# A change to a kernel

A Trainium2 kernel in raw Bass. Each change is traced through the code before it is run; then its result is given, and at the end why.

## The inputs

The reference program's inputs, by name, type and shape:

~~~text
L0_attn_x: float32 [16, 512, 256]
L0_attn_time_mix_k: float32 [1, 1, 256]
L0_attn_time_mix_v: float32 [1, 1, 256]
L0_attn_time_mix_r: float32 [1, 1, 256]
L0_attn_time_decay: float32 [16, 16]
L0_attn_time_first: float32 [16, 16]
L0_attn_Wk: float32 [256, 256]
L0_attn_Wv: float32 [256, 256]
L0_attn_Wr: float32 [256, 256]
L0_attn_Wo: float32 [256, 256]
L0_attn_ln_g: float32 [256]
L0_attn_ln_b: float32 [256]
L0_ffn_gate_weight: float32 [8, 256]
L0_ffn_w_gate: float32 [8, 128, 256]
L0_ffn_w_up: float32 [8, 128, 256]
L0_ffn_w_down: float32 [8, 256, 128]
L0_ffn_ws_gate: float32 [256, 256]
L0_ffn_ws_up: float32 [256, 256]
L0_ffn_ws_down: float32 [256, 256]
~~~

## The kernel

This version passes the check below. Parts that the changes do not touch are left out, as marked.

~~~python
from contextlib import ExitStack
import concourse.bass as bass
from concourse import mybir
F32 = mybir.dt.float32
F16 = mybir.dt.float16
U32 = mybir.dt.uint32
I32 = mybir.dt.int32
ALU = mybir.AluOpType
ACT = mybir.ActivationFunctionType
AX = mybir.AxisListType
P = 128
EPS = 1e-5
TOPK = 2
# ... lines 14 to 16 left out
NSEQ, T, C = 16, 512, 256
NE, NSH = 8, 2
NCH = NSH + NE
KC, NT = C // P, T // P
# ... lines 21 to 23 left out
PER = NSEQ // GROUPS
BLOCKS = PER * T * TOPK // P + NE
QUADS = BLOCKS // 4
assert BLOCKS % 4 == 0
REGION = PER * T + P
X_ROWS = NE * REGION + P
Y_ROWS = BLOCKS * P
MIX_K, MIX_V, MIX_R, DECAY, FIRST, LN_G, LN_B = range(7)
# ... lines 32 to 37 stand in the diff
    return s // PER
class Plan:
# ... lines 40 to 45 stand in the diff
        self.not_before[name, key] = not_before
        self.after[name, key] = [a for a in after if a is not None]
        self.urgency[name, key] = urgency
    def run(self, takes, frees, follows):
        n_free = {"bank": N_BANKS, "out": N_OUT, "xt": N_XT, "xq": N_XQ, "rows": N_ROWS, "hid": N_HID, "y": N_Y,
                  "norm": 1, "got0": 1, "got1": 1}
        free = {kind: [(-1.0, b, None) for b in range(n)] for kind, n in n_free.items()}
        has, had = {}, {}
        order = {e: [] for e in self.engines}
        line = {}
        turn = {}
        over, busy = {}, {e: 0.0 for e in order}
        left = {k: len(a) for k, a in self.after.items()}
        users = {}
        for k, a in self.after.items():
            for b in a:
                users.setdefault(b, []).append(k)
        ready = {e: [] for e in order}
        for k, n in left.items():
            if n == 0:
                ready[self.tasks[k][0]].append(k)
        events = [(at, None) for at in {0.0, *self.not_before.values()}]
        now, pair = 0.0, None
        while events:
            events.sort(key=lambda e: e[0])
            now = events[0][0]
            while events and events[0][0] <= now:
                _, k = events.pop(0)
                if k is None:
                    continue
                over[k] = now
                for taker, kind, b in frees(k):
                    free[kind].append((now, has[taker, kind][b], (taker, b)))
                for u in users.get(k, ()):
# ... lines 80 to 82 left out
            for e in order:
                if busy[e] > now:
                    continue
                best = None
                for k in ready[e]:
                    if self.not_before[k] > now:
                        continue
                    stream = follows(k)
                    if stream and stream[1] is not None:
                        if stream[1] not in turn.get(stream[0], {}):
                            continue
                        n = turn[stream[0]][stream[1]]
                        if line.get((k[0], stream[0]), 0) != n:
                            continue
                        if k[0] in self.BEHIND and line.get((self.BEHIND[k[0]], stream[0]), 0) < n:
                            continue
                    if any(len(free[kind]) < n for kind, n in takes(k)):
                        continue
                    if k[0] == "gate_up" and pair not in (None, k[1]):
                        continue
                    if best is None or self.urgency[k] < self.urgency[best]:
                        best = k
                if best is None:
                    continue
                k = best
                ready[e].remove(k)
                if k[0] == "gate_up":
                    pair = (*k[1][:3], k[1][3] + 1) if k[1][0] == "S" and k[1][3] + 1 < NSH else None
                for kind, n in takes(k):
                    free[kind].sort(key=lambda f: f[0])
                    got = [free[kind].pop(0) for _ in range(n)]
                    has[k, kind] = [b for _, b, _ in got]
                    had[k, kind] = [old for _, _, old in got]
                stream = follows(k)
                if stream:
                    if stream[1] is None:
                        mine = turn.setdefault(stream[0], {})
                        mine[stream[2]] = len(mine)
                    else:
                        line[k[0], stream[0]] = line.get((k[0], stream[0]), 0) + 1
# ... lines 123 to 128 stand in the diff
        missing = [k for k in self.tasks if k not in over]
        assert not missing, missing[:20]
        return order, has, had, turn, max(over.values())
def schedule():
    plan = Plan()
# ... lines 134 to 145 stand in the diff
    b_at = {s: t_at[s] + B_LAG for s in range(NSEQ)}
    add("act", "w_hi", (0, 0), 0.3, -9, lag=14.0)
    add("dve", "w_lo", (0, 0), 0.3, -9, [("w_hi", (0, 0))])
    last_split = 0
    for i, at in ((1, 2.0), (2, 24.0), (3, 40.0)):
        add("act", "w_hi", (i, 0), 2.6, at, [("w_hi", (last_split, 0))])
        add("dve", "w_lo", (i, 0), 3.2, at, [("w_hi", (i, 0)), ("w_lo", (last_split, 0))])
        last_split = i
    add("act", "w_hi", (4, 0), 1.5, 60, [("w_hi", (3, 0))])
    add("dve", "w_lo", (4, 0), 1.8, 60, [("w_hi", (4, 0)), ("w_lo", (3, 0))])
    add("pe", "o_bias", (), 0.9, 62, [("w_hi", (4, 0))])
    add("act", "o_bias_out", (), 0.4, 63, [("o_bias", ())])
    add("dve", "o_scale", (), 0.7, 63, [("o_bias", ()), ("w_lo", (4, 0))])
    add("pe", "o_mean", (), 0.9, 64, [("o_scale", ())])
    add("dve", "o_center", (), 0.9, 65, [("o_mean", ())])
    add("act", "w_hi", (5, 0), 0.6, 66, [("o_center", ())])
    add("dve", "w_lo", (5, 0), 0.7, 67, [("w_hi", (5, 0))])
# ... lines 163 to 197 stand in the diff
        add("pe", "total", (f, g), 0.1, at - 20, [("choose", rows[-1])])
        add("dve", "table", (f, g), 2.0, at - 19, [("total", (f, g))])
# ... lines 200 to 220 stand in the diff
        if s < PER:
            add("sp", "load", (s,), 0.6, -20 + s, lag=4.0 + 3 * s)
        else:
            add("sp", "load", (s,), 0.6, at - 12, [("load", (s - 1,)), ("w_lo", (3, 0)) if s >= 2 * PER else None],
                lag=4.0)
        moments("1", s, at, [("load", (s,))])
        rows_of("A", s, "1", at)
# ... lines 228 to 236 stand in the diff
        for j in range(6):
            old = [("mix_hi", (s, j - N_MIX)), ("mix_lo", (s, j - N_MIX))] if j >= N_MIX else []
            prev = [("mix", (s, j - 1))] if j else []
            add("dve", "mix", (s, j), 0.77, at + 12 + j, [("diff", (s,))] + old + prev)
# ... lines 241 to 247 stand in the diff
                [("kv_proj", (s, m)), back("scan_turn", s), back("o_lo", s)])
# ... lines 249 to 266 stand in the diff
        gathered("B", s, b_at[(group_of(s) + 1) * PER - 1] + 100 + 12 * (s % PER))
        add("sp", "store", (s,), 0.6, at + 200, [("combine", ("B", s, h)) for h in range(HALVES)])
    for g in range(GROUPS):
        experts("A", g, t_at[g * PER] - E_LEAD, 5.0)
        experts("B", g, b_at[(g + 1) * PER - 1] + EB_LAG, 5.0)
    uses = {"turn2": 2, "kv_proj": 2, "r_proj": 2, "scan_turn": 2, "out_proj": 2, "router": 1, "rank": 1,
            "total": 1, "table_turn": 1, "o_bias": 1, "o_mean": 1, "gate_up": 2}
    def takes(k):
        name, key = k
        if name == "down":
            return (("out", 2),) if key[0] == "E" or key[3] == 0 else ()
        if name in uses:
            return (("bank", uses[name]),)
        if name == "norm" and key[0] != "2":
            return (("norm", 1),)
        if name == "gather":
            return ((f"got{key[2]}", 1),)
        return {"turn_rows": (("xt", 1),), "fetch": (("xq", 1),), "row_hi": (("rows", 1),),
                "silu": (("hid", 1),), "evac": (("y", 1),)}.get(name, ())
    done_of = {}
    def frees(k):
        name, key = k
        out = []
        def gone(taker, kind, b, count=1):
            done_of[taker, kind, b] = done_of.get((taker, kind, b), 0) + 1
            if done_of[taker, kind, b] == count:
                out.append((taker, kind, b))
        if name == "silu":
            gone(("gate_up", key), "bank", 0)
        elif name == "gated":
            gone(("gate_up", key), "bank", 1)
        elif name == "mix_in":
            gone(("turn2", key[:1]), "bank", key[1])
        elif name == "k_copy":
            gone(("kv_proj", key), "bank", 0)
        elif name == "kv":
            gone(("kv_proj", key), "bank", 1)
        elif name == "r_copy":
            gone(("r_proj", key[:1]), "bank", key[1])
        elif name in ("stats_o", "out_resid", "evac", "resid"):
            taker = {"stats_o": ("scan_turn", key), "out_resid": ("out_proj", key), "evac": ("down", key),
                     "resid": ("down", ("S", *key, 0))}[name]
            for b in range(2):
                gone(taker, "out" if name in ("evac", "resid") else "bank", b)
        elif name in ("top2", "places", "table", "table_out", "o_scale", "o_center"):
            taker = {"top2": "router", "places": "rank", "table": "total", "table_out": "table_turn",
                     "o_scale": "o_bias", "o_center": "o_mean"}[name]
            gone((taker, key), "bank", 0)
        if name == "row_lo":
            gone(("norm", ("1" if key[0] == "A" else "3", key[1])), "norm", 0)
        elif name == "scatter":
            gone(("row_hi", key[:2]), "rows", 0, NT)
        elif name == "gate_up" and key[0] == "E":
            gone(("fetch", key[1:]), "xq", 0)
        elif name == "down":
            gone(("silu", key), "hid", 0)
        elif name == "combine":
            gone(("gather", key), f"got{key[2]}", 0)
        elif name == "y_store":
            gone(("evac", ("E", *key)), "y", 0)
        if (name == "gate_up" and key[0] == "S") or name == "router":
            gone(("turn_rows", key[1:3] if name == "gate_up" else key), "xt", 0, NSH + 1)
        return out
    def follows(k):
        name, key = k
        if name == "norm" and key[0] != "2":
            return "rows", None, ("A" if key[0] == "1" else "B", key[1])
        if name in ("row_hi", "row_lo", "turn_rows", "router", "top2", "route_exp", "choose", "rank",
                    "weights", "places"):
            return "rows", key
        if name == "gate_up":
            return "chunks", None, key
        if name in ("silu", "gated", "hidden_hi", "hidden_lo", "down"):
            return "chunks", key
# ... lines 341 to 349 stand in the diff
        for name, key in tasks:
            seen[name] = nth[name, key] = seen.get(name, 0) + 1
    def val(name, *key, per=1, part=None):
        return (nth[name, key] - 1) * per + (per if part is None else part + 1)
    chunks = list(streams["chunks"])
    chunk_no = {key: i for i, key in enumerate(chunks)}
    quads = list(streams["quads"])
    quad_no = {key: n for n, key in enumerate(quads)}
    assert quads == [key[1:] for key in chunks if key[0] == "E"]
    row_sets = list(streams["rows"])
    row_no = {fs: n for n, fs in enumerate(row_sets)}
    got_by = [[key for name, key in order["pool"] if name == "gather" and key[2] == h] for h in range(HALVES)]
    with ExitStack() as ctx:
        def sb(name, shape, dt=F32):
            return ctx.enter_context(nc.sbuf_tensor(name, shape, dt))
        def sem(name):
            return ctx.enter_context(nc.semaphore(name))
        ps = ctx.enter_context(nc.psum_tensor("ps", [P, 8, 512], F32))
        w_hi = [sb(f"w_hi{p}", [P, NCH * P], F16) for p in range(DOWN)] + [sb("wd_hi", [P, 2, NCH * P], F16)]
        w_lo = [sb(f"w_lo{p}", [P, NCH * P], F16) for p in range(DOWN)] + [sb("wd_lo", [P, 2, NCH * P], F16)]
# ... lines 370 to 396 left out
        rows = sb("rows", [P, N_ROWS, NT, 2 * C], F16)
        xt = sb("xt", [P, N_XT, 2 * KC, T], F16)
        xq = sb("xq", [P, N_XQ, 2 * KC, T], F16)
        y_sb = sb("y_sb", [P, N_Y, NT, C])
        hid = sb("hid", [P, N_HID, T])
# ... lines 402 to 404 left out
        ones = sb("ones", [P, P], F16)
        earlier = sb("earlier", [P, P], F16)
        zeros = sb("zeros", [P, 2 * C], F16)
# ... lines 408 to 418 left out
        rstd_t = {n: sb(f"rstd{n}", [P, NT]) for n in LNS}
# ... lines 420 to 438 left out
        back = sb("back", [P, PER * NT * TOPK])
# ... lines 440 to 459 left out
        scattered = [sem(f"scattered{b}") for b in range(N_ROWS)]
# ... lines 461 to 487 left out
        table_turned, table_out = sem("table_turned"), sem("table_out")
# ... lines 489 to 498 left out
        def released(name, key, b):
            if name == "gate_up":
                return (silu_done, gated_done)[b], chunk_no[key] + 1
            if name == "down":
                if key[0] == "E":
                    return evac_done, val("evac", *key, per=2, part=b)
                return resid_done, val("resid", *key[1:3], per=2, part=b)
            if name == "turn2":
                return mix_in_done, val("mix_in", *key, b)
            if name == "kv_proj":
                return (k_copied, kv_done)[b], val(("k_copy", "kv")[b], *key)
            if name == "r_proj":
                return r_copied, val("r_copy", *key, b)
            if name == "scan_turn":
                return stats_done["o"], val("stats_o", *key)
            if name == "out_proj":
                return out_resid_done, val("out_resid", *key, per=NT, part=2 * b + 1)
            if name == "router":
                return logits_out, val("top2", *key)
            if name == "rank":
                return place_done, val("places", *key)
            if name == "total":
                return table_step, val("table", *key, per=7, part=1)
            if name == "table_turn":
                return table_out, val("table_out", *key)
# ... lines 524 to 526 left out
        def bank_of(name, key, b):
            return has[(name, key), "out" if name == "down" else "bank"][b] + (N_BANKS if name == "down" else 0)
        block = ctx.enter_context(nc.Block())
        @block.sync
        def _(sp):
# ... lines 532 to 534 left out
            def load(s):
                if s >= NSEQ // 2:
                    sp.wait_ge(w_split, 4)
                if s >= 4:
                    sp.wait_ge(x_in[s % 4], 16 * (s // 4))
                sp.dma_start(acc[:, s], x_tok[s]).then_inc(x_in[s % 4], 16)
            def turn_rows(f, s):
                n = row_no[f, s]
                sp.wait_ge(row_hi_done, val("row_hi", f, s))
                sp.wait_ge(row_lo_done, val("row_lo", f, s))
                if n >= N_XT:
                    old = row_sets[n - N_XT]
                    sp.wait_ge(up_done, chunk_no["S", *old, NSH - 1] + 1)
                    sp.wait_ge(router_done, val("router", *old))
                for j in range(NT):
                    sp.dma_start_transpose(xt[:, n % N_XT, :, j * P:(j + 1) * P],
                                           rows[:, n % N_ROWS, j, :]).then_inc(xt_in[n % N_XT], 16)
            def tails(f, g):
                sp.wait_ge(table_done, val("table", f, g))
# ... lines 554 to 557 left out
                for e in range(NE):
                    sp.dma_start(to[bass.ds(at[e], P), :], zeros[:]).then_inc(tails_in, 16)
                sp.dma_start(to[NE * REGION:NE * REGION + P, :], zeros[:]).then_inc(tails_in, 16)
            def fetch(f, g, q):
                n = quad_no[f, g, q]
                if q == 0:
                    sp.wait_ge(table_out, val("table_out", f, g))
                    n_rows = row_no[f, (g + 1) * PER - 1] + 1
                    for b in range(N_ROWS):
                        sp.wait_ge(scattered[b], 16 * NT * TOPK * uses(n_rows, b, N_ROWS))
                    sp.wait_ge(tails_in, 16 * (NE + 1) * val("tails", f, g))
                at = nc.values_load_multi_w_load_instructions(
                    tab[f, g][0:1, 4 * q:4 * q + 4], engines=SP_ONLY, min_val=0, max_val=NE * REGION,
                    skip_runtime_bounds_check_because="the table is made of bounded counts")[1]
                if n >= N_XQ:
                    sp.wait_ge(up_done, chunk_no["E", *quads[n - N_XQ]] + 1)
                for i in range(4):
                    sp.dma_start_transpose(xq[:, n % N_XQ, :, i * P:(i + 1) * P],
                                           xs[f, g][bass.ds(at[i], P), :])\
                        .then_inc(xq_in[n % N_XQ], 16)
            def y_store(f, g, q):
                n = quad_no[f, g, q]
                sp.wait_ge(evac_done, val("evac", "E", f, g, q, per=2))
                sp.dma_start(ys[f, g][4 * q * P:4 * (q + 1) * P, :].rearrange("(j p) c -> p j c", p=P),
                             y_sb[:, n % N_Y]).then_inc(y_stored[n % N_Y], 16)
            def store(s):
                sp.wait_ge(combined, max(val("combine", "B", s, h) for h in range(HALVES)))
                sp.dma_start(out_tok[s], acc[:, s]).then_inc(stored, 16)
            do = {"load": load, "turn_rows": turn_rows, "tails": tails, "fetch": fetch,
                  "y_store": y_store, "store": store}
            tasks = order["sp"]
            load(0)
            sp.dma_start(r_stage[:], w_router).then_inc(router_in, 16)
            for i, (first, last) in enumerate(SPLITS):
                for c in range(first, last):
                    sp.dma_start(w_stage[:, c].rearrange("p u n -> p (u n)"), w_chunks[c]).then_inc(w_in[i], 16)
                if i + 1 < PER:
                    load(i + 1)
            sp.dma_start(a_stage, w_attn).then_inc(attn_in, 16)
# ... lines 597 to 599 left out
            sp.wait_ge(stored, 16 * NSEQ)
        @block.gpsimd
        def _(pool):
# ... lines 603 to 607 left out
            g.memset(zeros[:], 0.0).then_inc(const_set, 1)
            g.memset(ones32, 1.0 / C).then_inc(const_set, 1)
            g.memset(ones[:], 1.0).then_inc(const_set, 1)
# ... lines 611 to 614 left out
            def rstd(n, s):
# ... lines 616 to 630 left out
            def rstd_o(s):
# ... lines 632 to 635 left out
                if s > 0:
                    pool.wait_ge(out_resid_done, val("out_resid", s - 1, per=NT))
                g.tensor_tensor(rstd_t["o"][:], var_eps["o"][:], neg_half[:], ALU.pow)\
                    .then_inc(rstd_done["o"], 1)
            def route_exp(f, s):
                pool.wait_ge(max_done, val("top2", f, s))
# ... lines 642 to 645 left out
            def scatter(f, s, j):
                n = row_no[f, s]
                pool.wait_ge(pos_done, val("places", f, s))
                pool.wait_ge(row_hi_done, val("row_hi", f, s))
                pool.wait_ge(row_lo_done, val("row_lo", f, s))
                for k in range(TOPK):
                    g.indirect_dma_start(
                        out=xs[f, group_of(s)],
                        out_offset=bass.IndirectOffsetOnAxis(ap=pos[:, n % N_ROWS, j, k:k + 1], axis=0),
                        in_=rows[:, n % N_ROWS, j, :], in_offset=None)\
                        .then_inc(scattered[n % N_ROWS], 16)
            def gather(f, s, h):
                n = got_by[h].index((f, s, h))
                pool.wait_ge(y_placed, val("y_places", f, group_of(s)))
                n_quads = quad_no[f, group_of(s), QUADS - 1] + 1
                for b in range(N_Y):
                    pool.wait_ge(y_stored[b], 16 * uses(n_quads, b, N_Y))
                if n > 0:
                    pool.wait_ge(combined, val("combine", *got_by[h][n - 1]))
# ... lines 665 to 672 left out
            def bias(s):
# ... lines 674 to 678 left out
            do = {"rstd": rstd, "rstd_o": rstd_o, "route_exp": route_exp, "scatter": scatter,
                  "gather": gather, "bias": bias}
            for name, key in order["pool"]:
                do[name](*key)
        @block.tensor
        def _(pe):
            expert_cols = {}
            def bank_free(name, key, b):
                old = had[(name, key), "out" if name == "down" else "bank"][b]
                if old:
# ... lines 689 to 696 stand in the diff
                    if (f, s) == ("A", 0):
                        pe.wait_ge(w_split, 2)
                    pe.wait_ge(xt_in[n % N_XT], 64 * (n // N_XT + 1))
                    cols = slice(c * P, (c + 1) * P)
                    for b, done in ((0, gate_done), (1, up_done)):
                        bank = bank_free("gate_up", key, b)
                        for k in range(KC):
                            hi, lo = xt[:, n % N_XT, k, :], xt[:, n % N_XT, KC + k, :]
                            nc.tensor.matmul(ps[:, bank, :], w_hi[2 * k + b][:, cols], hi, start=(k == 0), stop=False)
                            nc.tensor.matmul(ps[:, bank, :], w_hi[2 * k + b][:, cols], lo, start=False, stop=False)
                            mm = nc.tensor.matmul(ps[:, bank, :], w_lo[2 * k + b][:, cols], hi, start=False,
# ... lines 708 to 710 left out
                g, q = which
                n = quad_no[f, g, q]
                if q == 0:
                    pe.wait_ge(w_split, 4)
                    pe.wait_ge(table_out, val("table_out", f, g))
                first = nc.values_load_multi_w_load_instructions(
                    tab[f, g][1:2, 4 * q:4 * q + 4], engines=[mybir.EngineType.PE], min_val=NSH * P,
# ... lines 718 to 720 left out
                for b, done in ((0, gate_done), (1, up_done)):
                    bank = bank_free("gate_up", key, b)
                    for j in range(4):
                        half = ps[:, bank, j * P:(j + 1) * P]
                        cols = bass.ds(first[j], P)
                        for k in range(KC):
                            hi = xq[:, n % N_XQ, k, j * P:(j + 1) * P]
                            lo = xq[:, n % N_XQ, KC + k, j * P:(j + 1) * P]
                            nc.tensor.matmul(half, w_hi[2 * k + b][:, cols], hi, start=(j == 0 and k == 0),
                                             stop=False, skip_group_check=True)
                            nc.tensor.matmul(half, w_hi[2 * k + b][:, cols], lo, start=False, stop=False,
                                             skip_group_check=True)
                            mm = nc.tensor.matmul(half, w_lo[2 * k + b][:, cols], hi, start=False,
                                                  stop=(j == 3 and k == KC - 1), skip_group_check=True)
                    mm.then_inc(done, 1)
# ... lines 736 to 741 stand in the diff
                last = what == "E" or which[1] == NSH - 1
                if first:
                    out = [bank_free("down", key, b) for b in range(2)]
                else:
                    out = [bank_of("down", (what, f, which[0], 0), b) for b in range(2)]
                b = i % N_HID
                for j in range(NT):
                    tok = slice(j * P, (j + 1) * P)
                    half = ps[:, out[j // 2], (j % 2) * C:(j % 2 + 1) * C].rearrange("p (h n) -> p h n", h=2)
                    cols = slice(which[1] * P, (which[1] + 1) * P) if what == "S" else bass.ds(expert_cols[key][j], P)
# ... lines 752 to 755 left out
                    mm = nc.tensor.matmul(half, hid_h[:, b, tok], w_lo[DOWN][:, :, cols], start=False,
                                          stop=(last and j % 2 == 1), skip_group_check=True)
                mm.then_inc(down_done, 1)
            def router(f, s):
# ... lines 760 to 763 left out
                bank = bank_free("router", (f, s), 0)
                for j in range(NT):
                    tok = slice(j * P, (j + 1) * P)
                    cell = ps[:, bank, j * 2 * NE:(j + 1) * 2 * NE]
                    for k in range(KC):
                        nc.tensor.matmul(cell, xt[:, n % N_XT, k, tok],
                                         r_both[:, k, :, :].rearrange("p h e -> p (h e)"),
                                         start=(j == 0 and k == 0), stop=False, skip_group_check=True)
                        mm = nc.tensor.matmul(cell[:, 0:NE], xt[:, n % N_XT, KC + k, tok], r_both[:, k, 0, :],
# ... lines 773 to 775 left out
            def rank(f, s):
                bank = bank_free("rank", (f, s), 0)
                pe.wait_ge(either_done, val("choose", f, s))
                here = ps[:, bank, 0:NT * NE].rearrange("p (j e) -> p j e", j=NT)
                mm = nc.tensor.matmul(here, earlier[:], either[:], start=True, stop=False, skip_group_check=True)
                for j in range(NT - 1):
                    mm = nc.tensor.matmul(here[:, j + 1:, :], ones[:],
                                          either[:, j:j + 1, :].to_broadcast([P, NT - 1 - j, NE]),
                                          start=False, stop=False, skip_group_check=True)
                if s % PER:
                    pe.wait_ge(carry_done, val("choose", f, s - 1))
                    mm = nc.tensor.matmul(here, ones[:],
# ... lines 788 to 790 left out
            def total(f, g):
                bank = bank_free("total", (f, g), 0)
                pe.wait_ge(carry_done, val("choose", f, (g + 1) * PER - 1))
                nc.tensor.matmul(ps[:, bank, 0:NE], ones[:], carry[f][:, 0, :], start=True, stop=True)\
                    .then_inc(total_done, 1)
            def table_turn(f, g):
                bank = bank_free("table_turn", (f, g), 0)
                pe.wait_ge(table_done, val("table", f, g))
# ... lines 799 to 804 stand in the diff
                    for j in range(NT):
                        mm = nc.tensor.transpose(ps[:, bank, j * P:(j + 1) * P],
                                                 norm2[:, j, m * P:(m + 1) * P], ident[:])
                    mm.then_inc(turned2, 1)
            def project(s, bank, which, m):
                for k in range(KC):
                    cols, j = slice(m * P, (m + 1) * P), which * KC + k
                    if m == 0:
                        pe.wait_ge(mix_hi_done, val("mix_hi", s, j))
                        pe.wait_ge(mix_lo_done, val("mix_lo", s, j))
                    nc.tensor.matmul(ps[:, bank, :], a_hi[:, which, k, cols], mix_h[:, j, :],
                                     start=(k == 0), stop=False)
                    nc.tensor.matmul(ps[:, bank, :], a_hi[:, which, k, cols], mix_l[:, j, :],
                                     start=False, stop=False)
                    mm = nc.tensor.matmul(ps[:, bank, :], a_lo[:, which, k, cols], mix_h[:, j, :],
# ... lines 820 to 831 stand in the diff
            def scan_turn(s):
                pe.wait_ge(received, s + 1)
                for b in range(2):
                    bank = bank_free("scan_turn", (s,), b)
                    for j in range(2):
                        for m in range(KC):
                            t0 = (2 * b + j) * P
                            mm = nc.tensor.transpose(ps[:, bank, j * C + m * P:j * C + (m + 1) * P],
                                                     state[:, m, t0:t0 + P], ident[:])
# ... lines 841 to 846 stand in the diff
                pe.wait_ge(o_lo_done, s + 1)
                for b in range(2):
                    for j in range(2):
                        tok = slice((2 * b + j) * P, (2 * b + j + 1) * P)
                        half = ps[:, bank[b], j * C:(j + 1) * C]
                        for k in range(KC):
# ... lines 853 to 859 left out
            def o_bias_mm():
                bank = bank_free("o_bias", (), 0)
                pe.wait_ge(attn_in, 16)
                pe.wait_ge(wide_done, 1)
                for k in range(KC):
                    mm = nc.tensor.matmul(ps[:, bank, 0:C], b_wide[:, k, :], a_stage[:, 3, k, :],
                                          start=(k == 0), stop=(k == KC - 1))
                mm.then_inc(bias_done, 1)
            def o_mean():
                bank = bank_free("o_mean", (), 0)
                pe.wait_ge(scaled_done, 1)
                for k in range(KC):
                    mm = nc.tensor.matmul(ps[:, bank, 0:C], ones32, a_stage[:, 3, k, :],
# ... lines 873 to 876 left out
            do = {"gate_up": gate_up, "down": down, "router": router, "rank": rank, "total": total,
                  "table_turn": table_turn, "turn2": turn2, "kv_proj": kv_proj, "r_proj": r_proj,
                  "scan_turn": scan_turn, "out_proj": out_proj, "o_bias": o_bias_mm, "o_mean": o_mean}
            for name, key in order["pe"]:
                do[name](*key)
        @block.scalar
        def _(act):
# ... lines 884 to 889 left out
            def split_hi(i, _):
# ... lines 891 to 911 left out
            def silu(*key):
# ... lines 913 to 916 left out
                nc.scalar.activation(hid[:, i % N_HID, :], ps[:, bank_of("gate_up", key, 0), :], ACT.Silu,
                                     scale=W_UNSCALE).then_inc(silu_done, 1)
            def hidden_hi(*key):
# ... lines 920 to 923 left out
                nc.scalar.copy(hid_h[:, i % N_HID, :], hid[:, i % N_HID, :]).then_inc(hi_done, 1)
            def evac(*key):
# ... lines 926 to 929 left out
                for b in range(2):
                    nc.scalar.copy(y_sb[:, n % N_Y, 2 * b:2 * b + 2, :].rearrange("p j c -> p (j c)"),
                                   ps[:, bank_of("down", key, b), :]).then_inc(evac_done, 1)
            def norm(n, s):
                act.wait_ge(rstd_done[n], s + 1)
                to = norm2 if n == "2" else norm32
                if n == "2" and s > 0:
                    act.wait_ge(bonus_done, val("bonus", s - 1, KC - 1))
                if n != "2" and row_no["A" if n == "1" else "B", s] > 0:
                    act.wait_ge(row_lo_done, row_no["A" if n == "1" else "B", s])
                for j in range(NT):
                    ins = nc.scalar.activation(to[:, j, :], acc[:, s, j, :], ACT.Identity,
                                               bias=shift_t[n][:, j:j + 1], scale=rstd_t[n][:, j:j + 1])
                ins.then_inc(norm_done[n], 1)
            def row_hi(f, s):
                n = row_no[f, s]
                act.wait_ge(norm_done["1" if f == "A" else "3"], s + 1)
                if n >= N_ROWS:
                    act.wait_ge(scattered[n % N_ROWS], 16 * NT * TOPK * (n // N_ROWS))
                nc.scalar.copy(rows[:, n % N_ROWS, :, 0:C], norm32[:]).then_inc(row_hi_done, 1)
            def mix_in(s, m):
# ... lines 951 to 953 left out
                nc.scalar.copy(shifted[:, m, 1:T + 1], ps[:, bank_of("turn2", (s,), m), :])\
# ... lines 955 to 960 left out
            def k_copy(s, m):
# ... lines 962 to 965 left out
                nc.scalar.activation(k_sb[:, m, :], ps[:, bank_of("kv_proj", (s, m), 0), :], ACT.Copy,
                                     scale=W_UNSCALE).then_inc(k_copied, 1)
            def r_copy(s, m):
                act.wait_ge(r_done, 2 * s + m + 1)
                act.wait_ge(mix_done, 6 * s + 6)
                nc.scalar.activation(r_sb[:, m, :], ps[:, bank_of("r_proj", (s,), m), :], ACT.Copy,
                                     scale=W_UNSCALE).then_inc(r_copied, 1)
            def o_hi(s):
# ... lines 974 to 977 left out
            def o_bias_out():
                act.wait_ge(bias_done, 1)
                nc.scalar.copy(o_bias[:], ps[:, bank_of("o_bias", (), 0), 0:C]).then_inc(bias_out, 1)
# ... lines 981 to 983 left out
            do = {"w_hi": split_hi, "silu": silu, "hidden_hi": hidden_hi, "evac": evac, "norm": norm,
                  "row_hi": row_hi, "mix_in": mix_in, "mix_hi": mix_hi, "k_copy": k_copy, "r_copy": r_copy,
                  "o_hi": o_hi, "o_bias_out": o_bias_out}
            for name, key in order["act"]:
                do[name](*key)
        @block.vector
        def _(dve):
            v = nc.vector
            def split_lo(i, _):
# ... lines 993 to 998 left out
                elif i <= len(SPLITS):
                    first, last = SPLITS[i - 1]
                    cols = slice(first * P, last * P)
                    for p in range(DOWN):
                        low(w_lo[p][:, cols].rearrange("p (c n) -> p c n", n=P), w_stage[:, first:last, p],
                            w_hi[p][:, cols].rearrange("p (c n) -> p c n", n=P))
                    for half in range(2):
                        ins = low(w_lo[DOWN][:, half, cols].rearrange("p (c n) -> p c n", n=P),
# ... lines 1007 to 1013 left out
            def gated(*key):
# ... lines 1015 to 1017 left out
                v.scalar_tensor_tensor(out=hid[:, i % N_HID, :], in0=ps[:, bank_of("gate_up", key, 1), :],
                                       scalar=W_UNSCALE, in1=hid[:, i % N_HID, :], op0=ALU.mult,
                                       op1=ALU.mult).then_inc(gated_done, 1)
            def hidden_lo(*key):
                i = chunk_no[key]
                dve.wait_ge(hi_done, i + 1)
                v.tensor_tensor(hid_l[:, i % N_HID, :], hid[:, i % N_HID, :], hid_h[:, i % N_HID, :], ALU.subtract)\
                    .then_inc(lo_done, 1)
            def resid(f, s):
                dve.wait_ge(down_done, chunk_no["S", f, s, NSH - 1] + 1)
                dve.wait_ge(norm_done["1" if f == "A" else "3"], s + 1)
                for b in range(2):
                    some = acc[:, s, 2 * b:2 * b + 2, :].rearrange("p j c -> p (j c)")
                    v.scalar_tensor_tensor(out=some, in0=ps[:, bank_of("down", ("S", f, s, 0), b), :],
                                           scalar=0.5 * W_UNSCALE, in1=some, op0=ALU.mult, op1=ALU.add)\
                        .then_inc(resid_done, 1)
            def combine(f, s, h):
                n = got_by[h].index((f, s, h))
                dve.wait_ge(y_in[h], 16 * 2 * TOPK * (n + 1))
                dve.wait_ge(resid_done, val("resid", f, s, per=2))
                dve.wait_ge(weights_done, val("weights", f, s))
                for k in range(TOPK):
                    if k == 1:
                        dve.wait_ge(first_added, val("combine", f, s, h))
# ... lines 1042 to 1046 left out
            def stats(n, s):
                if n == "1":
                    dve.wait_ge(x_in[s % 4], 16 * (s // 4 + 1))
                elif n == "2":
                    dve.wait_ge(combined, max(val("combine", "A", s, h) for h in range(HALVES)))
                else:
                    dve.wait_ge(out_resid_done, val("out_resid", s, per=NT))
# ... lines 1054 to 1064 left out
            def stats_o(s):
# ... lines 1066 to 1068 left out
                for j in range(NT):
                    half = ps[:, bank_of("scan_turn", (s,), j // 2), (j % 2) * C:(j % 2 + 1) * C]
# ... lines 1071 to 1078 left out
            def row_lo(f, s):
# ... lines 1080 to 1084 left out
            def top2(f, s):
# ... lines 1086 to 1104 left out
            def choose(f, s):
# ... lines 1106 to 1143 left out
            def places(f, s):
# ... lines 1145 to 1157 left out
                if n > N_ROWS:
                    dve.wait_ge(scattered[(n - 1) % N_ROWS], 16 * NT * TOPK * ((n - 1) // N_ROWS))
                v.tensor_copy(pos[:, (n - 1) % N_ROWS], pos32[f][:, s % PER]).then_inc(pos_done, 1)
            def table(f, g):
# ... lines 1162 to 1164 left out
                if n:
                    dve.wait_ge(table_turned, val("table", f, g) - 1)
                    dve.wait_ge(tails_in, 16 * (NE + 1) * (val("table", f, g) - 1))
# ... lines 1168 to 1187 left out
            def y_places(f, g):
# ... lines 1189 to 1191 left out
                dve.wait_ge(table_done, val("table", f, g))
                dve.wait_ge(pos_done, val("places", f, (g + 1) * PER - 1))
# ... lines 1194 to 1200 left out
                v.tensor_reduce(back[:], behind[:], AX.X, ALU.add).then_inc(behind_step, 1)
                dve.wait_ge(behind_step, 3 * n)
                v.tensor_tensor(y_pos[:, g * PER:(g + 1) * PER].rearrange("p s j k -> p (s j k)"),
                                flat, back[:], ALU.subtract).then_inc(y_placed, 1)
            def table_out_(f, g):
                dve.wait_ge(table_turned, val("table_turn", f, g))
                v.tensor_copy(tab[f, g][:], ps[0:2, bank_of("table_turn", (f, g), 0), 0:BLOCKS])\
                    .then_inc(table_out, 1)
# ... lines 1209 to 1214 left out
            def mix(s, j):
                which, m = divmod(j, KC)
# ... lines 1217 to 1226 left out
            def mix_lo(s, j):
# ... lines 1228 to 1236 left out
                v.scalar_tensor_tensor(out=kv_sb[:, m, :], in0=ps[:, bank_of("kv_proj", (s, m), 1), :],
                                       scalar=W_UNSCALE, in1=k_sb[:, m, :], op0=ALU.mult, op1=ALU.mult)\
# ... lines 1239 to 1243 left out
            def bonus(s, m):
# ... lines 1245 to 1247 left out
            def receive(s):
# ... lines 1249 to 1251 left out
            def o_lo(s):
# ... lines 1253 to 1256 left out
            def out_resid(s):
# ... lines 1258 to 1292 left out
def kernel(**inputs):
# ... lines 1294 to 1301 left out
    for c in range(shared):
        rows = slice(c * P, (c + 1) * P)
# ... lines 1304 to 1334 left out
~~~

## The check

Each version is built for the chip and then run in the instruction-level simulator with its race detector on. The run must end, and the outputs must be finite and agree with the reference within bounds. A version can fail by a data race, a semaphore race, a deadlock, NaN or inf, wrong values, a read of memory that it has not written, or a refusal by the build. The simulator fills memory that was never written with NaN and refuses most reads of bytes that still belong to an earlier tile.

## Change 1, to the kernel above

~~~diff
--- before.py
+++ after.py
@@ -32,6 +32,7 @@
 N_ROWS, N_XT, N_XQ, N_Y, N_HID, N_MIX = 3, 2, 3, 2, 2, 2
 N_BANKS, N_OUT = 6, 2
 HALVES = 2
+FILL = 0.6
 GATE_0, UP_0, GATE_1, UP_1, DOWN = range(5)
 SPLITS = ((0, NSH), (NSH, NSH + 4), (NSH + 4, NCH))
 def group_of(s):
@@ -40,6 +41,7 @@
     BEHIND = {"top2": "weights", "choose": "places", "route_exp": "weights"}
     def __init__(self):
         self.tasks, self.after, self.urgency, self.begun, self.not_before = {}, {}, {}, {}, {}
+        self.idle = {}
         self.engines = {e: [] for e in ("pe", "act", "dve", "pool", "sp")}
     def add(self, engine, name, key, us, urgency, after=(), lag=0.1, not_before=0.0):
         self.tasks[name, key] = engine, us, lag
@@ -123,6 +125,7 @@
                 order[e].append(k)
                 self.begun[k] = now
                 _, us, lag = self.tasks[k]
+                self.idle[k] = now - busy[e]
                 busy[e] = now + us
                 events.append((now + us, None))
                 events.append((now + us + lag, k))
@@ -134,12 +137,12 @@
     add = plan.add
     PACE = 46.0
     FIRST_A = 14.0
-    FIRST_T = 150.0
-    A_LEAD = 188.0
+    FIRST_T = 160.0
+    A_LEAD = 197.0
     A_GAP = 16.0
     E_LEAD = 63.0
     B_LAG = 60.0
-    EB_LAG = 57.0
+    EB_LAG = 35.0
     t_at = {s: FIRST_T + PACE * s for s in range(NSEQ)}
     a_at = {s: FIRST_A + 11.0 * s if s < 2 * PER else t_at[group_of(s) * PER] - A_LEAD + A_GAP * (s % PER)
             for s in range(NSEQ)}
@@ -163,35 +166,35 @@
     def back(name, s, *more):
         return (name, (s - 1, *more)) if s > 0 else None
     def moments(n, s, at, after):
-        add("dve", "stats", (n, s), 2.4, at, after + [("rstd", (n, s - 1)) if s else None],
+        add("dve", "stats", (n, s), 1.9, at, after + [("rstd", (n, s - 1)) if s else None],
             not_before=at - 5 if n == "1" and s >= 2 * PER else 0.0)
-        add("pool", "rstd", (n, s), 2.1, at + 2, [("stats", (n, s)), ("norm", (n, s - 1)) if s else None])
+        add("pool", "rstd", (n, s), 2.45, at + 2, [("stats", (n, s)), ("norm", (n, s - 1)) if s else None])
     def rows_of(f, s, n, at):
-        add("act", "norm", (n, s), 2.4, at + 5, [("rstd", (n, s))])
+        add("act", "norm", (n, s), 2.1, at + 5, [("rstd", (n, s))])
         add("act", "row_hi", (f, s), 1.05, at + 8, [("norm", (n, s))])
         add("dve", "row_lo", (f, s), 1.25, at + 9, [("row_hi", (f, s))])
-        add("sp", "turn_rows", (f, s), 5.2, at + 10, [("row_lo", (f, s))], lag=3.0)
+        add("sp", "turn_rows", (f, s), 5.3, at + 10, [("row_lo", (f, s))], lag=1.6)
         for c in range(NSH):
             chunk("S", f, s, c, at + 19 + 2 * c, [("turn_rows", (f, s)), ("w_lo", (1, 0))])
-        add("dve", "resid", (f, s), 1.4, at + 27, [("down", ("S", f, s, c)) for c in range(NSH)])
-        add("pe", "router", (f, s), 1.0, at + 18, [("turn_rows", (f, s)), ("w_lo", (0, 0))])
-        add("dve", "top2", (f, s), 2.0, at + 20, [("router", (f, s))])
+        add("dve", "resid", (f, s), 1.32, at + 27, [("down", ("S", f, s, c)) for c in range(NSH)])
+        add("pe", "router", (f, s), 0.6, at + 18, [("turn_rows", (f, s)), ("w_lo", (0, 0))])
+        add("dve", "top2", (f, s), 1.55, at + 20, [("router", (f, s))])
         add("pool", "route_exp", (f, s), 1.7, at + 21, [("top2", (f, s))])
-        add("dve", "choose", (f, s), 1.1, at + 22, [("top2", (f, s))])
+        add("dve", "choose", (f, s), 0.95, at + 22, [("top2", (f, s))])
         add("pe", "rank", (f, s), 0.4, at + 23, [("choose", (f, s))])
         add("dve", "weights", (f, s), 1.0, at + 25, [("route_exp", (f, s))])
         add("dve", "places", (f, s), 1.0, at + 24,
             [("rank", (f, s)), ("y_places", (f, group_of(s) - 1)) if s >= PER and s % PER == 0 else None])
         for j in range(NT):
-            add("pool", "scatter", (f, s, j), 2.2, at + 26, [("places", (f, s))], lag=2.5)
+            add("pool", "scatter", (f, s, j), 2.4, at + 26, [("places", (f, s))], lag=2.5)
     def chunk(what, f, a, b, at, after):
         key = (what, f, a, b)
-        add("pe", "gate_up", key, 2.65, at, after)
+        add("pe", "gate_up", key, 3.3 if what == "E" else 2.75, at, after)
         add("act", "silu", key, 0.6, at + 1.5, [("gate_up", key)])
         add("dve", "gated", key, 0.7, at + 2, [("silu", key)])
         add("act", "hidden_hi", key, 0.63, at + 3, [("gated", key)])
         add("dve", "hidden_lo", key, 0.72, at + 4, [("hidden_hi", key)])
-        add("pe", "down", key, 1.33, at + 5, [("hidden_lo", key)])
+        add("pe", "down", key, 1.45, at + 5, [("hidden_lo", key)])
     def experts(f, g, at, gap):
         rows = [(f, s) for s in range(g * PER, (g + 1) * PER)]
         before_this = ("A", g - 1) if f == "A" else ("B", g - 1)
@@ -200,21 +203,21 @@
         add("pe", "table_turn", (f, g), 0.2, at - 18, [("table", (f, g))])
         add("dve", "table_out", (f, g), 0.2, at - 17, [("table_turn", (f, g))])
         add("dve", "y_places", (f, g), 1.6, at, [("table", (f, g)), ("places", rows[-1])])
-        add("sp", "tails", (f, g), 3.3, at - 17, [("table", (f, g))], lag=2.0)
+        add("sp", "tails", (f, g), 5.2, at - 17, [("table", (f, g))], lag=2.0)
         scattered = [("scatter", (*fs, j)) for fs in rows for j in range(NT)]
         for q in range(QUADS):
-            add("sp", "fetch", (f, g, q), 6.0, at - 10 + gap * q,
-                [("tails", (f, g)), ("table_out", (f, g))] + scattered, lag=2.5)
+            add("sp", "fetch", (f, g, q), 5.9, at - 10 + gap * q,
+                [("tails", (f, g)), ("table_out", (f, g))] + scattered, lag=1.8)
             key = ("E", f, g, q)
             chunk(*key, at + gap * q, [("fetch", (f, g, q)), ("w_lo", (3, 0))])
-            add("act", "evac", key, 1.2, at + gap * q + 8, [("down", key)])
-            add("sp", "y_store", (f, g, q), 0.6, at + gap * q + 9, [("evac", key)], lag=4.0)
+            add("act", "evac", key, 1.1, at + gap * q + 8, [("down", key)])
+            add("sp", "y_store", (f, g, q), 0.6, at + gap * q + 9, [("evac", key)], lag=3.6)
     def gathered(f, s, at):
         g = group_of(s)
         for h in range(HALVES):
-            add("pool", "gather", (f, s, h), 4.2, at + h,
-                [("y_store", (f, g, QUADS - 1)), ("y_places", (f, g))], lag=2.7)
-            add("dve", "combine", (f, s, h), 2.0, at + 8 + h, [("gather", (f, s, h)), ("resid", (f, s)),
+            add("pool", "gather", (f, s, h), 4.9, at + h,
+                [("y_store", (f, g, QUADS - 1)), ("y_places", (f, g))], lag=2.0)
+            add("dve", "combine", (f, s, h), 1.85, at + 8 + h, [("gather", (f, s, h)), ("resid", (f, s)),
                                                               ("weights", (f, s))])
     for s in range(NSEQ):
         at = a_at[s]
@@ -228,9 +231,9 @@
         at = t_at[s]
         gathered("A", s, at - 14)
         moments("2", s, at, [("combine", ("A", s, h)) for h in range(HALVES)])
-        add("act", "norm", ("2", s), 2.4, at + 5, [("rstd", ("2", s)), ("bonus", (s - 1, KC - 1)) if s else None])
+        add("act", "norm", ("2", s), 2.1, at + 5, [("rstd", ("2", s)), ("bonus", (s - 1, KC - 1)) if s else None])
         add("pool", "bias", (s,), 2.5, at + 8, [("norm", ("2", s)), ("o_bias_out", ())])
-        add("pe", "turn2", (s,), 1.9, at + 7, [("norm", ("2", s))])
+        add("pe", "turn2", (s,), 1.3, at + 7, [("norm", ("2", s))])
         for m in range(KC):
             add("act", "mix_in", (s, m), 0.6, at + 9, [("turn2", (s,)), back("mix", s, 5)])
         add("dve", "diff", (s,), 1.25, at + 10, [("mix_in", (s, m)) for m in range(KC)] + [back("receive", s)])
@@ -241,7 +244,7 @@
             add("act", "mix_hi", (s, j), 0.63, at + 12.5 + j, [("mix", (s, j)), back("r_proj", s)])
             add("dve", "mix_lo", (s, j), 0.7, at + 13 + j, [("mix_hi", (s, j))])
         for m in range(KC):
-            add("pe", "kv_proj", (s, m), 5.3, at + 17 + m,
+            add("pe", "kv_proj", (s, m), 2.8, at + 17 + m,
                 [("mix_lo", (s, j)) for j in range(4)] + [("w_lo", (4, 0))]
                 + ([("kv_proj", (s, m - 1))] if m else []))
             add("act", "k_copy", (s, m), 0.62, at + 20 + 2 * m,
@@ -249,18 +252,18 @@
             add("dve", "kv", (s, m), 0.7, at + 21 + 2 * m, [("k_copy", (s, m))])
             add("dve", "scan", (s, m), 1.22, at + 22 + 2 * m, [("kv", (s, m))])
             add("dve", "bonus", (s, m), 0.77, at + 23 + 2 * m, [("scan", (s, m))])
-        add("pe", "r_proj", (s,), 5.3, at + 21, [("mix_lo", (s, j)) for j in range(6)] + [("kv_proj", (s, KC - 1))])
+        add("pe", "r_proj", (s,), 2.8, at + 21, [("mix_lo", (s, j)) for j in range(6)] + [("kv_proj", (s, KC - 1))])
         for m in range(KC):
             add("act", "r_copy", (s, m), 0.62, at + 26, [("r_proj", (s,))])
         add("dve", "receive", (s,), 1.25, at + 28, [("bonus", (s, m)) for m in range(KC)]
             + [("r_copy", (s, m)) for m in range(KC)])
-        add("pe", "scan_turn", (s,), 1.9, at + 30, [("receive", (s,))])
+        add("pe", "scan_turn", (s,), 1.2, at + 30, [("receive", (s,))])
         add("act", "o_hi", (s,), 1.05, at + 30, [("receive", (s,)), back("out_proj", s)])
-        add("dve", "o_lo", (s,), 1.5, at + 31, [("o_hi", (s,))])
-        add("dve", "stats_o", (s,), 2.45, at + 32, [("scan_turn", (s,)), back("rstd_o", s)])
-        add("pool", "rstd_o", (s,), 1.9, at + 34, [("stats_o", (s,)), back("out_resid", s)])
+        add("dve", "o_lo", (s,), 1.3, at + 31, [("o_hi", (s,))])
+        add("dve", "stats_o", (s,), 1.9, at + 32, [("scan_turn", (s,)), back("rstd_o", s)])
+        add("pool", "rstd_o", (s,), 1.5, at + 34, [("stats_o", (s,)), back("out_resid", s)])
         add("pe", "out_proj", (s,), 2.7, at + 33, [("o_lo", (s,)), ("o_hi", (s,)), ("w_lo", (5, 0))])
-        add("dve", "out_resid", (s,), 2.0, at + 37, [("rstd_o", (s,)), ("out_proj", (s,)), ("bias", (s,))])
+        add("dve", "out_resid", (s,), 1.75, at + 37, [("rstd_o", (s,)), ("out_proj", (s,)), ("bias", (s,))])
         at = b_at[s]
         moments("3", s, at, [("out_resid", (s,))])
         rows_of("B", s, "3", at)
@@ -341,9 +344,9 @@
         if name == "fetch":
             return "quads", None, key
         return None
-    return plan.run(takes, frees, follows)
+    return *plan.run(takes, frees, follows), plan.idle
 def program(nc, x, w_chunks, w_attn, w_router, channels, consts_in, xs, ys, out):
-    order, has, had, streams, _ = schedule()
+    order, has, had, streams, _, idle = schedule()
     nth = {}
     for tasks in order.values():
         seen = {}
@@ -689,8 +692,13 @@
                     (old_name, old_key), old_b = old
                     pe.wait_ge(*released(old_name, old_key, old_b))
                 return bank_of(name, key, b)
+            def keep_on(name, key, bank):
+                for _ in range(int(FILL * min(idle[name, key], 8.0) / 0.22)):
+                    nc.tensor.matmul(ps[:, bank, :], ones[:], zeros[:], start=True, stop=True)
             def gate_up(what, f, *which):
                 key = (what, f, *which)
+                first_bank = bank_free("gate_up", key, 0)
+                keep_on("gate_up", key, first_bank)
                 if what == "S":
                     s, c = which
                     n = row_no[f, s]
@@ -736,6 +744,8 @@
             def down(what, f, *which):
                 key = (what, f, *which)
                 i = chunk_no[key]
+                if what == "E" or which[1] == 0:
+                    keep_on("down", key, bank_free("down", key, 0))
                 pe.wait_ge(hi_done, i + 1)
                 pe.wait_ge(lo_done, i + 1)
                 first = what == "E" or which[1] == 0
@@ -799,6 +809,7 @@
                 nc.tensor.transpose(ps[0:2, bank, 0:BLOCKS], rows_of[0:BLOCKS, :], ident[0:BLOCKS, 0:BLOCKS])\
                     .then_inc(table_turned, 1)
             def turn2(s):
+                keep_on("turn2", (s,), bank_free("turn2", (s,), 0))
                 pe.wait_ge(norm_done["2"], s + 1)
                 for m in range(KC):
                     bank = bank_free("turn2", (s,), m)
@@ -820,12 +831,14 @@
                                           start=False, stop=(k == KC - 1))
                 return mm
             def kv_proj(s, m):
+                keep_on("kv_proj", (s, m), bank_free("kv_proj", (s, m), 0))
                 if m == 0 and s == 0:
                     pe.wait_ge(w_split, 5)
                 for b, done in ((0, k_done), (1, v_done)):
                     bank = bank_free("kv_proj", (s, m), b)
                     project(s, bank, b, m).then_inc(done, 1)
             def r_proj(s):
+                keep_on("r_proj", (s,), bank_free("r_proj", (s,), 0))
                 for m in range(KC):
                     bank = bank_free("r_proj", (s,), m)
                     project(s, bank, 2, m).then_inc(r_done, 1)
@@ -841,6 +854,7 @@
                 mm.then_inc(scan_turned, 1)
             def out_proj(s):
                 bank = [bank_free("out_proj", (s,), b) for b in range(2)]
+                keep_on("out_proj", (s,), bank[0])
                 if s == 0:
                     pe.wait_ge(w_split, 6)
                 pe.wait_ge(o_hi_done, s + 1)
~~~

### Trace

1. The hunks, in order.
- `FILL = 0.6` is a new constant.
- `self.idle` is a new dict, and `run` stores `now - busy[e]` in it before `busy[e]` is updated.
- FIRST_T, A_LEAD, EB_LAG and many task durations and lags change, so the per-engine orders, slot numbers and bank numbers may move.
- `schedule` returns one more value and `program` unpacks it.
- `keep_on` is new: PE matmuls of `ones` and `zeros` into a whole PSUM bank.
- `keep_on` calls go into gate_up, down, turn2, kv_proj, r_proj and out_proj. No semaphore is added and none is removed.

2. Python plumbing. `run` ends with `return order, has, had, turn, max(over.values())`, five values. `*plan.run(...), plan.idle` makes six, and `order, has, had, streams, _, idle` takes six. Keys: chunk tasks are added as `(what, f, a, b)` and gate_up/down build `(what, f, *which)`, the same tuple. turn2, r_proj and out_proj use `(s,)`, kv_proj `(s, m)`; both match the `add` calls. Every started task passes `self.idle[k] = ...`, so there is no KeyError.

3. Fill counts. The first PE task has `busy` 0, so a first filled task with 20 us of idle is capped: 0.6 * 8.0 / 0.22 = 21.8, so 21 matmuls. A 1 us gap gives 2; a zero gap gives none. A task starts only when `busy[e] <= now`, so the count is never negative.

4. Operand legality. `ones` is [128, 128] F16, `zeros` is [128, 2*C] = [128, 512] F16, and the output `ps[:, bank, :]` is [128, 512] F32, 2 KiB. The Trainium skill's PSUM page allows one matmul output up to one 2 KiB bank, so this is exactly full and legal. 1 times 0 gives 0, so no NaN is made.

5. Do `ones` and `zeros` exist before the first fill? They are written by `g.memset(zeros[:], 0.0).then_inc(const_set, 1)` and a memset near it, and `keep_on` has no wait on `const_set`. In gate_up the fill now sits before `pe.wait_ge(xt_in...)`, and a bank with no old user gives no wait. If gate_up were the first PE task, 21 matmuls could read unwritten bytes, unless a left-out line of PE waits first.

6. So the first PE task has to be found. Estimate for s = 0: load 0.6 + 4.0 = 4.6; stats 1.9 to about 6.6; rstd 2.45 to about 9.2; norm 2.1 to about 11.4; row_hi to about 12.5; row_lo to about 13.9; turn_rows 5.3 + 1.6 to about 21. The w_hi (0,0) lag ends at 14.3; w_lo (0,0) follows at about 14.8. w_hi (1,0) runs to about 17 and w_lo (1,0) to about 20.4, or later if DVE is busy. o_bias needs w_hi (4,0), behind 2.6 + 2.6 + 2.6 + 1.5 us from 14.3, so not before about 24. At about 21 router ("A", 0) is ready. gate_up also needs w_lo (1,0), so it is ready then or later.

7. When both are ready, router has urgency 14 + 18 = 32 and gate_up has 14 + 19 = 33; the least urgency wins. gate_up needs the same turn_rows, and a strictly earlier ready time is not possible unless w_lo (0,0) came after w_lo (1,0), which the chain `("w_lo", (last_split, 0))` forbids. The router's stream turn is line 0, so it is not held back. A free bank is available to it. Router goes first.

8. Router reads `xt[:, n % N_XT, k, tok]`; its opening waits are left out. It needs one on `xt_in` for its own data, as no earlier PE task would have waited for it. Through that: turn_rows waits `row_hi_done`, row_hi waits `norm_done`, norm waits `rstd_done`, and pool issues rstd after the memsets. The skill says that consecutive Pool instructions are no barrier between Q7 cores, but each core takes its own instructions in order, and rstd's semaphore fires when all eight cores are done. Thus the memsets are complete for every core when `rstd_done` rises. The ordering is indirect but reaches PE before its first fill. Whether the unseen lines also wait on `const_set` is not shown; the rest rests on this chain.

9. Are filled banks free? `bank_free` waits `pe.wait_ge(*released(old_name, old_key, old_b))` whenever `had` names an old owner, and every fill takes its bank from `bank_free`. gate_up fills its bank 0 only after the old reader; bank b = 1 gets its own wait later. down E uses `evac_done` with part=b, down S uses `resid_done`. out_proj has both banks waited before the fill of `bank[0]`. Waiting twice on the same threshold changes nothing.

10. Does a fill destroy a partial sum? The down group for S spans chunks 0 and 1 in the same two banks. The guard `if what == "E" or which[1] == 0` fills only for the opening chunk, so chunk 1 (accumulating) is untouched. kv_proj fills the bank of its own key, (s, 0) and (s, 1) having separate bank pairs. The previous holders' results have been evacuated.

11. Leftover written-bits: a fill has start=True and sets all 512 columns. gate_up S opens with `start=(k == 0)`, E with `start=(j == 0 and k == 0)`, project with `start=(k == 0)`. The skill states that `first_mm` clears the bits of the whole 2 KiB bank on the quadrants written, so quarters 1 to 3 of an E bank overwrite afresh. down's start flag lies in left-out lines; a reused bank already carries set bits, and the previous values would otherwise be added. turn2's transposes write the four quarters of a bank; even if one accumulated, it would add onto 0. That closes the arithmetic.

12. Two PE writes into one bank with no semaphore: matmuls start and complete in program order per the TensorE page, and the fills use all 128 rows, the same row tile as the real matmuls. No DVE or ACT reader is signalled by a fill, so semaphore counts are unchanged.

13. Deadlock from moved waits? In gate_up the bank wait moved ahead of `w_split` and `xt_in`; in down ahead of `hi_done`. Between old and new place PE raises no increment, so the set of conditions before the next signal is the same.

14. The re-timed schedule. Thresholds come from `val`, `row_no`, `chunk_no` and `quad_no`, recomputed from the new order. Hard counts such as `2 * s + m + 1` on `r_done` rest on the s order, which `back` dependencies hold. `assert quads == [...]` could fail if A and B quads interleave. For PER = 4 (four x_in lanes suggest it; the line that sets `GROUPS` is left out), A of g+1 is planned at t+121 to 166 and B of g at t+138+60+35 = t+233 to 278, with A of g+2 from t+305. The windows stay apart, though actual lateness cannot be replayed by hand.

15. Weighing. No certain fault was found. The riskiest new access is the first read of `ones` and `zeros` without a `const_set` wait, closed by router being first on PE and by the `rstd_done` to `xt_in` chain. Residual risk is a re-timed order tripping an assertion or an unseen wait, and a race detector that does not credit the indirect order. The forecast is a pass.

Verdict before the run: it passes the check (chance of passing: 75 in 100).

### Result

The version deadlocked.

~~~text
DeadlockException: Deadlock detected!
simulate(): machine quiescent with 9 timeline(s) still parked — deadlock:
  Core 0: PL waits for ACT, ACT waits for PL.
  Core 0: PL is stuck at I-4985 (TensorTensor, kernel.py:679): norm_done2 (Sem165) is 8 and must be >= 9. ACT I-25816 (Activation, kernel.py:955) would add 1, but comes 5 instructions after I-25810, where ACT is stuck; 7 more instructions would add to it.
  Core 0: ACT is stuck at I-25810 (TensorCopy, kernel.py:963): scattered0 (Sem118) is 832 and must be >= 896. PL I-4991 (DMACopy, kernel.py:655) would add 16, but comes 3 instructions after I-4985, where PL is stuck; 35 more instructions would add to it.
  Core 0: DVE is stuck at I-29686 (TensorTensor, kernel.py:1097): row_hi_done (Sem167) is 21 and must be >= 22. ACT I-25810 (TensorCopy, kernel.py:963) would add 1, but ACT is stuck at it; 10 more instructions would add to it.
  Core 0: PE is stuck at I-15871 (EventSemaphore, just before kernel.py:817): norm_done2 (Sem165) is 8 and must be >= 9. ACT I-25816 (Activation, kernel.py:955) would add 1, but comes 5 instructions after I-25810, where ACT is stuck; 7 more instructions would add to it.
  Core 0: SP is stuck at I-1807 (EventSemaphore, just before kernel.py:553): row_hi_done (Sem167) is 21 and must be >= 22. ACT I-25810 (TensorCopy, kernel.py:963) would add 
~~~

## Trying a fix

`ACT` waits in `row_hi` for `scattered0` at 896 = 128 * 7, so n = 21. At 832, four increments of 16 are missing: two `scatter` tasks of set 18. The first missing one, PL I-4991, stands behind `bias(8)`, which waits for `norm_done2` 9, and that norm stands behind `row_hi`. The message is cut in its `SP` line. `run` accepts any free `rows` slot, and `scatter` follows no stream, so the changed durations and lags likely let set 19 or 20 free its slot before 18; the program insists on slot n % 3. The plan can draw slots in ring order and order scatters by row set, since `fetch` also waits for all earlier sets. The same slip is open for `xt` and `y_sb`, and `gather` counts every earlier `y_store`. No semaphore wait needs changing.

~~~diff
--- before.py
+++ after.py
@@ -40,4 +40,6 @@
 class Plan:
     BEHIND = {"top2": "weights", "choose": "places", "route_exp": "weights"}
+    TIMES = {"scatter": NT}
+    RINGS = ("xt", "xq", "rows", "hid", "y")
     def __init__(self):
         self.tasks, self.after, self.urgency, self.begun, self.not_before = {}, {}, {}, {}, {}
@@ -54,4 +56,5 @@
         free = {kind: [(-1.0, b, None) for b in range(n)] for kind, n in n_free.items()}
         has, had = {}, {}
+        drawn = {kind: 0 for kind in self.RINGS}
         order = {e: [] for e in self.engines}
         line = {}
@@ -95,9 +98,12 @@
                             continue
                         n = turn[stream[0]][stream[1]]
-                        if line.get((k[0], stream[0]), 0) != n:
+                        if line.get((k[0], stream[0]), 0) // self.TIMES.get(k[0], 1) != n:
                             continue
                         if k[0] in self.BEHIND and line.get((self.BEHIND[k[0]], stream[0]), 0) < n:
                             continue
                     if any(len(free[kind]) < n for kind, n in takes(k)):
+                        continue
+                    if any(kind in drawn and drawn[kind] % n_free[kind] not in [b for _, b, _ in free[kind]]
+                           for kind, _ in takes(k)):
                         continue
                     if k[0] == "gate_up" and pair not in (None, k[1]):
@@ -112,5 +118,7 @@
                     pair = (*k[1][:3], k[1][3] + 1) if k[1][0] == "S" and k[1][3] + 1 < NSH else None
                 for kind, n in takes(k):
-                    free[kind].sort(key=lambda f: f[0])
+                    free[kind].sort(key=lambda f: (kind in drawn and f[1] != drawn[kind] % n_free[kind], f[0]))
+                    if kind in drawn:
+                        drawn[kind] += 1
                     got = [free[kind].pop(0) for _ in range(n)]
                     has[k, kind] = [b for _, b, _ in got]
@@ -344,4 +352,10 @@
         if name == "fetch":
             return "quads", None, key
+        if name == "scatter":
+            return "rows", key[:2]
+        if name == "evac":
+            return "quads", key[1:]
+        if name == "y_store":
+            return "quads", key
         return None
     return *plan.run(takes, frees, follows), plan.idle
~~~

The plan can now begin `row_hi` of set 21 only after all scatters of set 18, so the engine orders can no longer close this circle. Scatters stay in row-set order, four to a set, and `evac` and `y_store` stay in quad order. The new order may trip the `quads` assertion or expose a left-out wait that the plan does not model. No wait or buffer changes, so a pass is likely, with that residue. Chance of passing: 80 in 100.

The patched version passed the check.

The run confirms that the deadlock is gone and that the `quads` assertion holds; the patched version was not run on a chip. The patch cures the fault. It gives up overtaking: a `scatter` of a later row set can no longer pass one of an earlier set, nor an `evac` or `y_store` one of an earlier quad, nor can a task take a free slot out of ring order. For `rows` the ring rule and the stream orders overlap.

## Why change 1 failed

A planned order cannot hang if every wait in the emitted code is already met in the plan when its task begins. A wait that the plan does not model may close a circle, as this one did. No printed line of the passing kernel secured that for `rows`; its timings evidently gave an order that met the waits. `keep_on` adds no planned time. These are real semaphore waits on in-order queues, and the Trainium skill's hang page names unsatisfiable waits as a cause, so a chip would hang too (not run).

The trace in hindsight. Step 14 failed. It closed the re-timing with "Thresholds come from `val`, `row_no`, `chunk_no` and `quad_no`, recomputed from the new order". Recomputed thresholds give the right count; they do not show that the planned order can meet it. Step 13 asked about deadlock only for moved waits.

No step compared `n % N_ROWS` with the planner's choice by free time, or noticed that `follows` omits `scatter`. Step 15 put the remaining risk on an assertion, "an unseen wait" or the race detector, but the wait that hung is printed in `row_hi`.

Of overlaps in time, step 14 checked only that the expert windows stay apart. Its sums are right for PER = 4, but the row sets overlap: with `t_at[s]` = 160 + 46s, `b_at[6]` is 496 and `b_at[7]` is 542, while `a_at[12]` to `a_at[15]` are 515, 531, 547 and 563. A and B scatters can therefore compete by urgency. The hang shows that sets did overtake: with three slots, the plan could begin `row_hi` of set 21 before the last scatters of set 18 only in a slot that set 19 or 20 had left.

To carry over. When a change re-times a planner that fixes instruction order, check that the plan models each wait the code emits: that each ring slot it gives out is the slot computed as `n % N`, above all where slots can be released out of turn, and that it waits for, or orders, every task whose increments a threshold counts.
